# A change to a kernel

A Trainium2 kernel in raw Bass. Each change is traced through the code before it is run; then its result is given, and at the end why.

## The kernel

This version passes the check below. Parts that the changes do not touch are left out, as marked.

~~~python
from contextlib import ExitStack
import numpy as np
import concourse.bass as bass
from concourse import mybir
F32 = mybir.dt.float32
F32R = mybir.dt.float32r
BF16 = mybir.dt.bfloat16
I32 = mybir.dt.int32
U32 = mybir.dt.uint32
ALU = mybir.AluOpType
ACT = mybir.ActivationFunctionType
AX = mybir.AxisListType.X
P = 128
B, S, D = 8, 512, 256
# ... lines 15 to 19 left out
E, I, IS = 16, 1024, 512
CAP = T * 2 // E
BITS = 30
PER = BITS // (B - 2)
CT = CAP // P
# ... lines 25 to 48 left out
def wait_alone(eng, tally, sem, value):
    eng.wait_ge(sem, value)
    eng.sem_inc(tally[eng.engine], 1)
def build(nc, d):
    with ExitStack() as ctx:
        def sem(name):
            return ctx.enter_context(nc.semaphore(name))
# ... lines 56 to 60 left out
        d["hn"] = scratch("h_rows", (T, D))
# ... lines 62 to 65 left out
        tally = {nc.vector.engine: sem("tally_dve"), nc.gpsimd.engine: sem("tally_pool"),
# ... lines 67 to 76 left out
        project(nc, d, sem, tally, ident, bias, eps, ks, qs, v, mask, ident16, qk_in, qk, qk_out)
        attend(nc, d, sem, tally, ks, qs, v, mask, ident16, qk_in, qk_out)
        att.close()
        mlp(nc, d, sem, tally, ident, eps)
def mlp(nc, d, sem, tally, ident, eps):
    TT = T // P
    with ExitStack() as ctx:
        def sb(name, shape, dt=F32):
            return ctx.enter_context(nc.sbuf_tensor(name, shape, dt))
        group = sb("group", [P, TT, E, CT], BF16)
        wparts = sb("wparts", [P, TT, E, 3], BF16)
        pm = sb("pm", [P, TT, E], BF16)
        probs = sb("probs", [P, NT, B, E])
# ... lines 90 to 92 left out
        before = sb("before", [P, P])
        lists = ExpertLists(nc, ctx, sem, pm, group, wparts)
        with ExitStack() as early:
            ht_b = early.enter_context(nc.sbuf_tensor("ht_b", [P, 3, 2, KD, S], F32R))
        weights = ExpertWeights(nc, ctx, sem)
        front(nc, d, sem, tally, ident, eps, group, wparts, pm, probs, seg, cur, blk, before, lists, weights, ht_b)
        weights.place_parts(nc, ctx)
        experts(nc, d, sem, tally, ident, lists, weights)
def project(nc, d, sem, tally, ident, bias, eps, ks, qs, vs, mask, ident16, qk_in, qk, out_s):
    with ExitStack() as ctx:
        def sb(name, shape, dt=F32):
            return ctx.enter_context(nc.sbuf_tensor(name, shape, dt))
# ... lines 105 to 141 left out
        with nc.Block() as block:
            @block.sync
            def _(sp):
# ... lines 145 to 153 left out
                def step(i, h, more):
                    b = i * 2 + h
                    if more:
# ... lines 157 to 190 left out
            def _(act):
# ... lines 192 to 210 left out
                def step(b, h, first, more):
                    if more:
                        std_of(b + 1)
                    qk_hi(b, h, first)
                    if more:
# ... lines 216 to 224 left out
            def _(dve):
                def norm(i, h, b, first):
# ... lines 227 to 229 left out
                    for t in range(NT):
                        wait_alone(dve, tally, stat_s, b * NT + (t + 1))
# ... lines 232 to 237 left out
                    for t in range(NT):
                        last = dve.tensor_scalar(xn[:, h, t], x[:, h, t], mv[:, t, 0:1], rstd[:, t:t + 1],
                                                 ALU.subtract, ALU.mult)
                    last.then_inc(xn_s, 1)
                def lo_parts(b, h):
                    dve.wait_ge(thi_s, b + 1)
                    dve.tensor_tensor(xt_lo[:, h], ps_t[:], xt_hi[:, h].bitcast(F32),
                                      ALU.subtract).then_inc(tlo_s, 1)
                def qk_lo(b, h):
                    for n in range(4):
                        w, m = n // 2, n % 2
                        dve.wait_ge(qhi_s, b * 4 + (n + 1))
                        dve.scalar_tensor_tensor(out=qk[:, h, 2 * w + 1, m, :, 0:P], in0=ps_qk[:, n].rearrange("p (k i) -> p k i", i=P),
                                                 scalar=bias[:, w, m:m + 1], in1=qk[:, h, 2 * w, m, :, 0:P].bitcast(F32),
                                                 op0=ALU.add, op1=ALU.subtract).then_inc(qlo_s, 1)
# ... lines 253 to 259 left out
                dve.tensor_tensor(w_lo[:], w32[:], w_hi[:].bitcast(F32), ALU.subtract).then_inc(wlo, 1)
# ... lines 261 to 275 left out
            def _(pe):
# ... lines 277 to 313 left out
                def step(b, h, first, more):
                    q_and_k(b, h, first)
                    if more:
# ... lines 317 to 329 left out
def attend(nc, d, sem, tally, ks, qs, vs, mask, ident16, qk_in, qk_out):
    with ExitStack() as ctx:
        def sb(name, shape, dt=F32):
            return ctx.enter_context(nc.sbuf_tensor(name, shape, dt))
# ... lines 334 to 339 left out
        on = sb("on", [P, 2, S])
# ... lines 341 to 374 left out
        with nc.Block() as block:
# ... lines 376 to 440 left out
            def _(dve):
                def maxima(u):
# ... lines 443 to 453 left out
                    dve.scalar_tensor_tensor(out=nm[:, 1], in0=m, scalar=-1.0, in1=nm[:, 0].bitcast(F32),
                                             op0=ALU.mult, op1=ALU.subtract).then_inc(neg_s, 1)
# ... lines 456 to 584 left out
def front(nc, d, sem, tally, ident, eps, group, wparts, pm, probs, seg_probs, cur, blk, before, lists, weights, ht_b):
# ... lines 586 to 589 left out
    sw32 = weights.w32[:, 0:SWC]
    wo32 = weights.w32[:, SWC:SWC + KD * D].rearrange("p (k n) -> p k n", k=KD)
    ga32 = weights.w32[:, SWC + KD * D:SWC + KD * (D + E)].rearrange("p (k n) -> p k n", k=KD)
    DC = NH * S // P
    with ExitStack() as ctx:
        def sb(name, shape, dt=F32):
            return ctx.enter_context(nc.sbuf_tensor(name, shape, dt))
        x1 = sb("x1", [P, T // P, D])
        logits = sb("logits", [P, NT, B, E])
# ... lines 599 to 605 left out
        gl = sb("gl", [P, NT, B, E])
# ... lines 607 to 621 left out
        ga_hi = sb("ga_hi", [P, KD, E], F32R)
        ga_lo = sb("ga_lo", [P, KD, E], F32R)
# ... lines 624 to 629 left out
        with ExitStack() as late:
            def sl(name, shape):
                return late.enter_context(nc.sbuf_tensor(name, shape, F32))
            past = sl("past", [P, CT, T // P * E])
# ... lines 634 to 637 left out
            slot1 = sl("slot1", [P, T // P * E])
            jt = sl("jt", [P, T // P * E])
        ot = sb("ot", [P, 2, KD, S])
        rd = sb("rd", [P, KD, S])
        hn = sb("hn", [P, 2, NT, D])
# ... lines 643 to 651 left out
        ps_g = ps_n[:, 64:64 + NT * E].rearrange("p (t e) -> p t e", t=NT)
        LIST = slice(16, 16 + lists.COLS)
# ... lines 654 to 716 left out
        with nc.Block() as block:
            @block.sync
            def _(sp):
# ... lines 720 to 733 left out
                def store_hn(b):
                    sp.wait_ge(hn_s, b + 1)
                    sp.dma_start(d["hn"].rearrange("(b t p) n -> b p t n", t=NT, p=P)[b], hn[:, b % 2]).then_inc(hn_out[b % 2], 16)
# ... lines 737 to 755 left out
                    if b == B - 1:
                        sp.wait_ge(rden_out, 16)
                    load_rd(b)
                for b in range(B - 3, B):
                    store_hn(b)
                sp.dma_start(bits_f[:], d["bits"]).then_inc(bits_in, 16)
                sp.dma_start(lists.iota32[:], d["iota"]).then_inc(lists.in_s, 16)
                sp.dma_start(lists.ids32[:], d["ids"]).then_inc(lists.in_s, 16)
                def store(b):
                    sp.wait_ge(yev_s, b * NT + NT)
                    sp.dma_start(d["out"].rearrange("(b t p) n -> b p t n", t=NT, p=P)[b],
                                 x1[:, b * NT:(b + 1) * NT]).then_inc(out_s[b % 2], 16)
                for b in range(4):
                    store(b)
                sp.wait_ge(up_s, 6 * KS_)
                for n in range(3):
                    weights.load(sp, d, 0, n)
                for b in range(4, B):
                    store(b)
                for h in range(2):
                    sp.wait_ge(out_s[h], 16 * (B // 2))
            @block.gpsimd
            def _(pool):
                def parts(b):
                    pool.wait_ge(othi_s, b + 1)
                    pool.tensor_tensor(ot_lo[:], ot[:, b % 2], ot_hi[:].bitcast(F32), ALU.subtract).then_inc(otlo_s, 1)
                def biased(b):
                    pool.wait_ge(x_in[b], 16)
                    xs = x1[:, b * NT:(b + 1) * NT]
                    pool.tensor_tensor(xs, xs, bo[:].unsqueeze(1).to_broadcast([P, NT, D]), ALU.add).then_inc(xb_s, 1)
                def low(g):
                    pool.wait_ge(hhi_s, g + 1)
                    if g >= HC:
                        pool.wait_ge(y_s, ((g - HC) // KS_ + 1) * NT)
                    pool.tensor_tensor(h_lo[:, g % HC], h32[:, g % 2], h_hi[:, g % HC].bitcast(F32),
                                       ALU.subtract).then_inc(hlo_s, 1)
                for dst, src in ((wo32, "Wo"), (ga32, "gate"), (bo[:], "bo")):
                    pool.dma_start(dst, d[src]).then_inc(w_in, 16)
                for dst, src in ((sw32, "Sw"), (blk[:], "blk"), (before[:], "before")):
                    pool.dma_start(dst, d[src]).then_inc(sw_in, 16)
                pool.wait_ge(w_in, 48)
                parts(0)
                biased(0)
                parts(1)
                biased(1)
                pool.wait_ge(swhi, 1)
                pool.tensor_tensor(sw_lo[:], sw32, sw_hi[:].bitcast(F32), ALU.subtract).then_inc(swlo, 1)
                parts(2)
                biased(2)
                biased(3)
                parts(3)
                low(0)
                low(1)
                parts(4)
                biased(4)
                low(2)
                biased(5)
                parts(5)
                low(3)
                biased(6)
                low(4)
                parts(6)
                biased(7)
                low(5)
                parts(7)
                low(6)
                low(7)
                for g in range(2 * KS_, GPS * KS_):
                    low(g)
                pool.wait_ge(soft_s, 5)
                pv = probs[:].rearrange("p q j e -> p (q j e)")
                w3 = wparts[:].rearrange("p t e c -> p (t e) c")
                rest = gl[:].rearrange("p q j e -> p (q j e)")
                pool.tensor_copy(w3[:, :, 0], pv).then_inc(w3_s, 1)
                pool.wait_ge(w3_s, 1)
                pool.tensor_tensor(rest, pv, w3[:, :, 0], ALU.subtract).then_inc(w3_s, 1)
                pool.wait_ge(w3_s, 2)
                pool.tensor_copy(w3[:, :, 1], rest).then_inc(w3_s, 1)
                pool.wait_ge(w3_s, 3)
                pool.tensor_tensor(w3[:, :, 2], rest, w3[:, :, 1], ALU.subtract).then_inc(w3_s, 1)
# ... lines 836 to 842 stand in the diff
                    act.wait_ge(on_s, b + 1)
                    if b >= 1:
                        act.wait_ge(wo_s, b * 2)
                    act.activation(ot_hi[:], ot[:, b % 2], ACT.Copy).then_inc(othi_s, 1)
                def std_of(b):
                    act.wait_ge(mv_s, b * NT + NT)
                    act.activation(std[:], mv[:, :, 1], ACT.Sqrt, bias=eps[:, 0:1]).then_inc(std_s, 1)
                def ht_part(b):
                    act.wait_ge(tr_s, b + 1)
                    if b == 3:
                        act.wait_ge(swlo, 1)
                    if b >= 6:
                        act.wait_ge(up_s, (b - 5) * KS_)
                        act.wait_ge(gate_s, b - 5)
                    act.activation(ht(b, 0), ps_t[:], ACT.Copy).then_inc(hthi_s, 1)
                def gelu(g):
                    act.wait_ge(ga_s, g + 1)
                    if g >= 2:
                        act.wait_ge(h_s, g - 1)
                    act.activation(ge[:, g % 2], ps_gu[:, 0], ACT.Gelu).then_inc(gelu_s, 1)
                def high(g):
                    act.wait_ge(h_s, g + 1)
                    if g >= HC:
                        act.wait_ge(y_s, ((g - HC) // KS_ + 1) * NT)
                    act.activation(h_hi[:, g % HC], h32[:, g % 2], ACT.Copy).then_inc(hhi_s, 1)
                act.wait_ge(w_in, 48)
                act.activation(wo_hi[:], wo32, ACT.Copy).then_inc(whi, 1)
                act.activation(ga_hi[:], ga32, ACT.Copy).then_inc(whi, 1)
                ot_part(0)
                ot_part(1)
                act.wait_ge(sw_in, 48)
                act.activation(sw_hi[:], sw32, ACT.Copy).then_inc(swhi, 1)
                std_of(0)
                ht_part(0)
                std_of(1)
                ot_part(2)
                gelu(0)
                ot_part(3)
                high(0)
                std_of(2)
                ht_part(1)
                gelu(1)
                high(1)
                ot_part(4)
                std_of(3)
                gelu(2)
                ht_part(2)
                high(2)
                gelu(3)
                ot_part(5)
                high(3)
                std_of(4)
                ht_part(3)
                gelu(4)
                high(4)
                ot_part(6)
                std_of(5)
                gelu(5)
                ht_part(4)
                high(5)
                gelu(6)
                ot_part(7)
                high(6)
                ht_part(5)
                std_of(6)
                gelu(7)
                high(7)
                std_of(7)
                gelu(8)
                ht_part(6)
                high(8)
                gelu(9)
                high(9)
                ht_part(7)
                gelu(10)
                high(10)
                act.wait_ge(soft_s, 2)
                act.activation(gl[:], gl[:], ACT.Exp).then_inc(ge_s, 1)
                for g in range(11, B * KS_):
                    gelu(g)
                    high(g)
            @block.vector
            def _(dve):
# ... lines 926 to 935 left out
                def norm(b):
                    for t in range(NT):
                        if t % 2 == 0:
                            wait_alone(dve, tally, x1_s, b * 2 + (t // 2 + 1))
                        dve.bn_stats(stats[:, t], x1[:, b * NT + t, :]).then_inc(stat_s, 1)
                    for t in range(NT):
                        wait_alone(dve, tally, stat_s, b * NT + (t + 1))
# ... lines 943 to 949 left out
                    for t in range(NT):
                        last = dve.tensor_scalar(hn[:, b % 2, t], x1[:, b * NT + t, :], mv[:, t, 0:1], rstd[:, t:t + 1],
                                                 ALU.subtract, ALU.mult)
                    last.then_inc(hn_s, 1)
                def ht_low(b):
                    dve.wait_ge(hthi_s, b + 1)
                    dve.tensor_tensor(ht(b, 1), ps_t[:], ht(b, 0).bitcast(F32), ALU.subtract).then_inc(htlo_s, 1)
# ... lines 957 to 965 left out
                def low(g):
                    dve.wait_ge(hhi_s, g + 1)
                    dve.tensor_tensor(h_lo[:, g % HC], h32[:, g % 2], h_hi[:, g % HC].bitcast(F32),
                                      ALU.subtract).then_inc(hlo_s, 1)
# ... lines 970 to 974 left out
                wide = [P, NT * B, E]
                def soften():
# ... lines 977 to 979 left out
                    dve.tensor_tensor(gl[:].rearrange(flat), logits[:].rearrange(flat),
                                      gmax[:].unsqueeze(2).to_broadcast(wide), ALU.subtract).then_inc(soft_s, 1)
# ... lines 982 to 989 left out
                def begin_search():
# ... lines 991 to 993 left out
                    dve.wait_ge(lists.in_s, 32)
                    dve.tensor_copy(lists.iota[:], lists.iota32[:]).then_inc(lists.const_s, 1)
                    dve.tensor_copy(lists.ids[:], lists.ids32[:]).then_inc(lists.const_s, 1)
# ... lines 997 to 1018 left out
                def done(ins):
# ... lines 1020 to 1022 left out
                def split_chosen():
# ... lines 1024 to 1032 left out
                    done(dve.tensor_tensor_scan(run[:], equal[:], zero[:], 0.0, ALU.add, ALU.add))
                def choose_equal():
                    dve.wait_ge(seg_n_s, 2)
                    done(dve.tensor_scalar(need[:], ps_n[:, 0:1], -1.0, float(CAP), ALU.mult, ALU.add))
                    done(dve.tensor_scalar(need[:], need[:], ps_n[:, 1:2], None, ALU.subtract))
                    done(dve.scalar_tensor_tensor(out=equal[:], in0=run[:], scalar=need[:, 0:1], in1=equal[:],
                                                  op0=ALU.is_le, op1=ALU.mult))
                    done(dve.tensor_tensor(above[:], above[:], equal[:], ALU.add))
                def number():
                    done(dve.tensor_tensor_scan(run[:], above[:], zero[:], 0.0, ALU.add, ALU.add))
                    done(dve.tensor_copy(n_sel[:], run[:, S - 1:S]))
                    assert n[0] == NUMBERED
                def number_all():
                    dve.wait_ge(seg_n_s, 3)
                    done(dve.scalar_tensor_tensor(out=run[:], in0=run[:], scalar=ps_n[:, 2:3], in1=above[:],
                                                  op0=ALU.add, op1=ALU.mult))
                def to_tokens():
                    dve.wait_ge(seg_n_s, 4)
                    done(dve.tensor_copy(slot1[:], ps_c[:]))
                    for c in range(1, CT):
                        dve.tensor_scalar(past[:, c], slot1[:], float(c * P), None, ALU.is_gt).then_inc(place_s, 1)
                    n[0] += CT - 1
                    dve.wait_ge(place_s, n[0])
                def slot_tile():
                    done(dve.tensor_tensor(past[:, 1], past[:, 1], past[:, 2], ALU.add))
                    done(dve.tensor_tensor(jt[:], past[:, 1], past[:, 3], ALU.add))
                def slot_row():
                    done(dve.tensor_scalar(past[:, 0], jt[:], -float(P), -1.0, ALU.mult, ALU.add))
                    done(dve.tensor_tensor(pm[:].rearrange("p t e -> p (t e)"), slot1[:], past[:, 0], ALU.add))
                def slot_group():
                    spread = [P, T // P * E, CT]
                    done(dve.tensor_tensor(group[:].rearrange("p t e g -> p (t e) g"), jt[:].unsqueeze(2).to_broadcast(spread),
                                           lists.iota32[:, 0:CT].unsqueeze(1).to_broadcast(spread), ALU.is_equal))
                divide(0)
                dve.wait_ge(whi, 2)
                dve.tensor_tensor(wo_lo[:], wo32, wo_hi[:].bitcast(F32), ALU.subtract).then_inc(wlo, 1)
                dve.tensor_tensor(ga_lo[:], ga32, ga_hi[:].bitcast(F32), ALU.subtract).then_inc(wlo, 1)
# ... lines 1070 to 1176 left out
                dve.wait_ge(lists.const_s, 2)
                dve.wait_ge(w3_s, 4)
                lists.make_rhs(dve, 0)
                for t in range(NT):
                    lists.make_hot(dve, 0, t)
                    add_shared(B - 1, t)
                lists.take(dve, 0, 0, ps_n[:, LIST])
            @block.tensor
            def _(pe):
# ... lines 1186 to 1198 left out
                def transposes(b):
# ... lines 1200 to 1202 left out
                    for k in range(KD):
                        for t in range(NT):
                            last = pe.transpose(ps_t[:, k, t * P:(t + 1) * P], hn[:, b % 2, t, k * P:(k + 1) * P], ident[:])
# ... lines 1206 to 1378 left out
                lists.product(pe, 0, ps_n[:, LIST])
class ExpertLists:
    COLS = CT * 5
    PARTS = 4
    SLOTS = 3
    TILES = T // P
    def __init__(self, nc, stack, sem, pm, group, wparts):
        def sb(name, shape, dt=F32):
            return stack.enter_context(nc.sbuf_tensor(name, shape, dt))
        self.pm, self.group, self.wparts = pm, group, wparts
        self.iota32 = sb("iota32", [P, P])
        self.iota = sb("iota", [P, P], BF16)
        self.ids32 = sb("ids32", [P, self.TILES, 2])
        self.ids = sb("ids", [P, self.TILES, 2], BF16)
        self.hot = sb("hot", [P, self.TILES, P], BF16)
        self.rhs = sb("rhs", [P, self.TILES, CT, 5], BF16)
        self.lst = sb("lst", [P, CT, 5])
        self.idx = sb("idx", [P, self.SLOTS, CT], U32)
        self.wsum = sb("wsum", [P, CT])
        self.wt = sb("wt", [P, self.SLOTS, CT])
        self.xg = sb("xg", [P, CT, D])
        self.in_s = sem("l_in")
        self.const_s = sem("l_const")
        self.hot_s = sem("l_hot")
        self.rhs_s = sem("l_rhs")
        self.product_s = sem("l_product")
        self.lst_s = sem("l_lst")
        self.idx_s = sem("l_idx")
        self.wsum_s = sem("l_wsum")
        self.wt_s = sem("l_wt")
        self.xg_in = sem("l_xg_in")
    def make_rhs(self, dve, e):
        for g in range(CT):
            sel = self.group[:, :, e, g].unsqueeze(2)
            dve.tensor_tensor(self.rhs[:, :, g, 0:2], self.ids[:], sel.to_broadcast([P, self.TILES, 2]), ALU.mult)
            last = dve.tensor_tensor(self.rhs[:, :, g, 2:5], self.wparts[:, :, e, :],
                                     sel.to_broadcast([P, self.TILES, 3]), ALU.mult)
        last.then_inc(self.rhs_s, 1)
    def make_hot(self, dve, e, c):
        n = self.TILES // self.PARTS
        ts = slice(c * n, (c + 1) * n)
        dve.tensor_tensor(self.hot[:, ts], self.pm[:, ts, e:e + 1].to_broadcast([P, n, P]),
                          self.iota[:].unsqueeze(1).to_broadcast([P, n, P]), ALU.is_equal).then_inc(self.hot_s, 1)
    def product(self, pe, e, bank):
        pe.wait_ge(self.rhs_s, e + 1)
        pe.wait_ge(self.hot_s, e * self.PARTS + self.PARTS)
        for t in range(self.TILES):
            last = pe.matmul(bank, self.hot[:, t], self.rhs[:, t].rearrange("p g c -> p (g c)"),
                             start=t == 0, stop=t == self.TILES - 1)
        last.then_inc(self.product_s, 1)
    def take(self, dve, e, s, bank):
        dve.wait_ge(self.product_s, e + 1)
        dve.tensor_copy(self.lst[:].rearrange("p g c -> p (g c)"), bank).then_inc(self.lst_s, 1)
        dve.wait_ge(self.lst_s, e + 1)
        dve.scalar_tensor_tensor(out=self.idx[:, s], in0=self.lst[:, :, 0], scalar=float(P), in1=self.lst[:, :, 1],
                                 op0=ALU.mult, op1=ALU.add).then_inc(self.idx_s, 1)
        dve.tensor_tensor(self.wsum[:], self.lst[:, :, 2], self.lst[:, :, 3], ALU.add).then_inc(self.wsum_s, 1)
        dve.wait_ge(self.wsum_s, e + 1)
        dve.tensor_tensor(self.wt[:, s], self.wsum[:], self.lst[:, :, 4], ALU.add).then_inc(self.wt_s, 1)
    def gather(self, pool, tally, rows, e, s, tiles=range(CT)):
        wait_alone(pool, tally, self.idx_s, e + 1)
        for c in tiles:
            pool.indirect_dma_start(self.xg[:, c], None, rows, bass.IndirectOffsetOnAxis(ap=self.idx[:, s, c:c + 1], axis=0)
                                    ).then_inc(self.xg_in, 16)
class ExpertWeights:
    COLS = 3 * KD * I
    STEP = COLS // KI
    def __init__(self, nc, stack, sem):
        self.w32 = stack.enter_context(nc.sbuf_tensor("w32", [P, self.COLS], F32))
        self.in_s = [sem(f"e_w_in{n}") for n in range(3)]
        self.hi_s = sem("e_whi")
        self.lo_s = sem("e_wlo")
    def place_parts(self, nc, stack):
        self.hi = stack.enter_context(nc.sbuf_tensor("w_hi", [P, 2, self.COLS], F32R))
        self.lo = stack.enter_context(nc.sbuf_tensor("w_lo", [P, 2, self.COLS], F32R))
    def load(self, sp, d, e, n):
        cs = slice(n * KD * I, (n + 1) * KD * I)
        sp.dma_start(self.w32[:, cs], d["We"][e, :, cs]).then_inc(self.in_s[n], 16)
    def hi_part(self, act, e, s, m):
        for n in range(m * self.STEP // (KD * I), (m * self.STEP + self.STEP - 1) // (KD * I) + 1):
# ... lines 1459 to 1469 stand in the diff
        def sb(name, shape, dt=F32):
            return ctx.enter_context(nc.sbuf_tensor(name, shape, dt))
        def up(w, s, n, k, m):
            o = (n * KD + k) * I + m * P
            return w[:, s, o:o + P]
        def down(w, s, k):
            o = 2 * KD * I + k * D
# ... lines 1477 to 1483 stand in the diff
        h32 = sb("h326", [P, HB, CAP])
        h_hi = sb("h_hi6", [P, KI, CAP], F32R)
        h_lo = sb("h_lo6", [P, KI, CAP], F32R)
        ys = sb("ys", [P, 2, CT, D])
        ps_gu = ctx.enter_context(nc.psum_tensor("ps_gu6", [P, 2, 2, CAP], F32))
        ps_y = ctx.enter_context(nc.psum_tensor("ps_y6", [P, 2, S], F32))
        ps_t = ctx.enter_context(nc.psum_tensor("ps_t6", [P, KD, CAP], F32))
        tr_s = sem("e_tr")
        xhi_s = sem("e_xhi")
        xlo_s = sem("e_xlo")
        gu_s = sem("e_gu")
        gelu_s = sem("e_gelu")
        h_s = sem("e_h")
        hhi_s = sem("e_hhi")
        hlo_s = sem("e_hlo")
# ... lines 1499 to 1522 stand in the diff
                        wait_alone(pool, tally, ys_s, e * CT + (c + 1))
                        if c == 0 and e > 0:
                            wait_alone(pool, tally, sc_s, e * (16 * CT))
                        pool.indirect_dma_start(d["out"], bass.IndirectOffsetOnAxis(ap=idx[:, e % SLOTS, c:c + 1], axis=0),
                                                ys[:, e % 2, c], None, compute_op=ALU.add).then_inc(sc_s, 16)
                pool.wait_ge(sc_s, E * 16 * CT)
            @block.scalar
            def _(act):
                def x_hi(e):
                    act.wait_ge(tr_s, e + 1)
                    for k in range(KD):
                        act.activation(xt_hi[:, k], ps_t[:, k], ACT.Copy).then_inc(xhi_s, 1)
                for m in range(KI):
                    weights.hi_part(act, 0, 0, m)
                x_hi(0)
                for e in range(E):
                    s, more = e % 2, e + 1 < E
                    for m in range(KI):
                        act.wait_ge(gu_s, e * KI + (m + 1))
                        if e > 0 or m >= 2:
                            act.wait_ge(h_s, e * KI + (m - 1))
                        act.activation(ge[:, m % 2], ps_gu[:, m % 2, 0], ACT.Gelu).then_inc(gelu_s, 1)
                        if e > 0 and m == 0:
                            act.wait_ge(y_s, e * CT)
                        if more and m < KI - 1:
                            weights.hi_part(act, e + 1, 1 - s, m)
                        act.wait_ge(h_s, e * KI + (m + 1))
                        act.activation(h_hi[:, m], h32[:, (e * KI + m) % HB], ACT.Copy).then_inc(hhi_s, 1)
                    if more:
                        weights.hi_part(act, e + 1, 1 - s, KI - 1)
                        x_hi(e + 1)
                    for c in range(CT):
                        act.wait_ge(y_s, e * CT + (c + 1))
                        if c == 0:
                            act.wait_ge(lists.wt_s, e + 1)
                            if e > 1:
                                act.wait_ge(sc_s, (e - 1) * (16 * CT))
                        act.activation(ys[:, s, c], ps_y[:, c % 2, 0:D], ACT.Copy,
                                       scale=wt[:, e % SLOTS, c:c + 1]).then_inc(ys_s, 1)
            @block.vector
            def _(dve):
                def prepare_list(e):
                    lists.make_rhs(dve, e)
                    for c in range(lists.PARTS):
                        lists.make_hot(dve, e, c)
                def x_lo(e):
                    for k in range(KD):
                        dve.wait_ge(xhi_s, e * KD + (k + 1))
# ... lines 1571 to 1581 stand in the diff
                        dve.wait_ge(gelu_s, e * KI + (m + 1))
# ... lines 1583 to 1593 stand in the diff
                        x_lo(e + 1)
                    if e + 2 < E:
                        prepare_list(e + 2)
            @block.tensor
            def _(pe):
                def transposes(e):
                    pe.wait_ge(lists.xg_in, e * (16 * CT) + 16 * CT)
                    for k in range(KD):
                        for c in range(CT):
                            last = pe.transpose(ps_t[:, k, c * P:(c + 1) * P], xg[:, c, k * P:(k + 1) * P], ident[:])
                    last.then_inc(tr_s, 1)
                transposes(0)
                for e in range(E):
                    s, more = e % 2, e + 1 < E
                    pe.wait_ge(wlo_s, e * KI + steps_of(1))
                    pe.wait_ge(xlo_s, e + 1)
                    for m in range(KI):
                        if e > 0 or m >= 2:
                            pe.wait_ge(h_s, e * KI + (m - 1))
                        for n in range(2):
                            c = 0
                            for k in range(KD):
                                for l, r in three(up(w_hi, s, n, k, m), xt_hi[:, k], up(w_lo, s, n, k, m), xt_lo[:, k]):
# ... lines 1617 to 1623 stand in the diff
                            transposes(e + 1)
                    pe.wait_ge(wlo_s, e * KI + KI)
                    def contract(t, ks):
                        ts = slice(t * P, (t + 1) * P)
                        for k in ks:
                            if t == 0:
                                pe.wait_ge(hlo_s, e * KI + (k + 1))
                            c = 3 * k
                            for l, r in three(h_hi[:, k, ts], down(w_hi, s, k), h_lo[:, k, ts], down(w_lo, s, k)):
                                last = pe.matmul(ps_y[:, t % 2, 0:D], l, r, start=c == 0, stop=c == 3 * KI - 1)
                                c += 1
                        return last
                    if e > 0:
                        pe.wait_ge(ys_s, e * CT)
                    contract(0, range(KI - 1))
                    contract(1, range(KI - 1))
                    contract(0, range(KI - 1, KI)).then_inc(y_s, 1)
                    contract(1, range(KI - 1, KI)).then_inc(y_s, 1)
                    for t in range(2, CT):
                        pe.wait_ge(ys_s, e * CT + (t - 1))
                        contract(t, range(KI)).then_inc(y_s, 1)
_OUT = ((B, S, D), "float32")
def _mask():
    p = np.arange(P)[:, None]
    c = np.arange(S)[None]
    near = np.abs(p - c) <= WIN
    first = np.where(near | (p == 0) | (c == 0), 0.0, NEG)
    z = np.arange(WZ[1])[None]
    far = z % ZC == WIN
    c = z - (z > WIN) - (z > WIN + ZC)
    rest = np.where(far | ((c >= p) & (c <= p + 2 * WIN)), 0.0, NEG)
    return np.concatenate([first, rest], 1).astype(np.float32)
def _layouts(a):
    def rows(w):
        return np.ascontiguousarray(w.reshape(-1, P, w.shape[-1]).transpose(1, 0, 2))
    def rows_e(w):
        return np.ascontiguousarray(w.reshape(w.shape[0], -1, P, w.shape[-1]).transpose(0, 2, 1, 3))
    g = {k.split("_", 2)[-1]: np.asarray(v) for k, v in a.items()}
    out = {"x": np.ascontiguousarray(g["x"].reshape(B, NT, P, D).transpose(0, 2, 1, 3))}
    def by_step(w):
        return np.ascontiguousarray(w.reshape(-1, UB, HQ, DH).transpose(0, 1, 3, 2).reshape(w.shape))
    out["Wv"] = rows(g["Wv"])
    out["Wo"] = rows(g["Wo"].reshape(KD, UB // KD, HQ, DH, D).transpose(0, 3, 1, 2, 4).reshape(NH * DH, D))
    for n in ("Wq", "Wk"):
        out[n] = rows(by_step(g[n]))
    for n in ("bq", "bk"):
        out[n] = np.ascontiguousarray(by_step(g[n]).reshape(KD, P).T)
    for n in ("bv", "bo"):
        out[n] = np.ascontiguousarray(np.broadcast_to(g[n], (P, D)))
    out["gate"] = rows(g["gate_w"].T)
    out["Sw"] = np.concatenate([rows(g[n].T).reshape(P, -1) for n in ("Sg", "Su", "Sd")], 1)
    out["We"] = np.concatenate([rows_e(g[n].transpose(0, 2, 1)).reshape(E, P, -1) for n in ("Wg", "Wu", "Wd")], 2)
    out["mask"] = _mask()
    out["ident"] = np.eye(P, dtype=np.float32)
    p = np.arange(P)
    same = p[:, None] % E == p[None] % E
    out["blk"] = same.astype(np.float32)
    out["before"] = (same & (p[:, None] < p[None])).astype(np.float32)
    bits = [2.0 ** (BITS - 1 - n) for n in range(BITS)] + [0.0]
    out["bits"] = np.ascontiguousarray(np.broadcast_to(np.array(bits, np.float32), (P, len(bits))))
    out["iota"] = np.ascontiguousarray(np.broadcast_to(p.astype(np.float32), (P, P)))
    tiles = np.arange(T // P).reshape(B, NT).T.reshape(-1)
    ids = np.stack(np.broadcast_arrays(tiles[None], p[:, None]), -1)
    out["ids"] = np.ascontiguousarray(ids.astype(np.float32))
    return out
def program(nc, arrays):
    d = {}
    for name, a in arrays.items():
        d[name] = nc.dram_tensor(f"in_{name}", a.shape, F32, kind="ExternalInput").ap()
    d["out"] = nc.dram_tensor("out", (T, D), F32, kind="ExternalOutput").ap()
    build(nc, d)
def kernel(**inputs):
    import concourse.bacc as _bacc
    from concourse.bass_utils import run_bass_kernel_spmd as _run
    arrays = _layouts(inputs)
    nc = _bacc.Bacc("TRN2", target_bir_lowering=False, num_devices=1)
    program(nc, arrays)
    r = _run(nc, [{f"in_{k}": v for k, v in arrays.items()}], core_ids=[0])
    return r.results[0]["out"].reshape(B, S, D)
~~~

## The check

Each version is built for the chip and then run in the instruction-level simulator with its race detector on. The run must end, and the outputs must be finite and agree with the reference within bounds. A version can fail by a data race, a semaphore race, a deadlock, NaN or inf, wrong values, a read of memory that it has not written, or a refusal by the build. The simulator fills memory that was never written with NaN and refuses most reads of bytes that still belong to an earlier tile.

## Change 1, to the kernel above

~~~diff
--- before.py
+++ after.py
@@ -836,7 +836,7 @@
                 pool.wait_ge(w3_s, 4)
                 for h in range(2):
                     pool.wait_ge(hn_out[h], 16 * (B // 2))
-                lists.gather(pool, tally, d["hn"], 0, 0, range(CT // 2))
+                lists.gather(pool, tally, d["hn"], 0, 0)
             @block.scalar
             def _(act):
                 def ot_part(b):
@@ -1459,11 +1459,11 @@
             act.wait_ge(self.in_s[n], e * 16 + 16)
         cs = slice(m * self.STEP, (m + 1) * self.STEP)
         act.activation(self.hi[:, s, cs], self.w32[:, cs], ACT.Copy).then_inc(self.hi_s, 1)
-    def lo_part(self, eng, e, s, m):
+    def lo_part(self, eng, e, s, m, done=None):
         eng.wait_ge(self.hi_s, e * KI + (m + 1))
         cs = slice(m * self.STEP, (m + 1) * self.STEP)
         eng.tensor_tensor(self.lo[:, s, cs], self.w32[:, cs], self.hi[:, s, cs].bitcast(F32),
-                          ALU.subtract).then_inc(self.lo_s, 1)
+                          ALU.subtract).then_inc(self.lo_s if done is None else done, 1)
 def experts(nc, d, sem, tally, ident, lists, weights):
     w_hi, w_lo, wlo_s = weights.hi, weights.lo, weights.lo_s
     with ExitStack() as ctx:
@@ -1477,7 +1477,8 @@
             return w[:, s, o:o + D]
         xg, wt, idx = lists.xg, lists.wt, lists.idx
         SLOTS = lists.SLOTS
-        LISTED, MOVED, HB = 1, 6, 3
+        LISTED, LATE, MOVED, HB = 1, 2, 6, 3
+        FIRST_POOL = (1, 4)
         xt_hi = sb("xt_hi6", [P, KD, CAP], F32R)
         xt_lo = sb("xt_lo6", [P, KD, CAP], F32R)
         ge = sb("ge6", [P, 2, CAP])
@@ -1499,24 +1500,30 @@
         y_s = sem("e_y")
         ys_s = sem("e_ys")
         sc_s = sem("e_scatter")
+        first_lo = sem("e_first_lo")
         def steps_of(w):
             return -(-(w + 1) * KD * I // weights.STEP)
+        def listed(e):
+            return LISTED if e else LATE
         with nc.Block() as block:
             @block.sync
             def _(sp):
                 for e in range(1, E):
                     for n in range(3):
                         sp.wait_ge(wlo_s, (e - 1) * KI + steps_of(n))
+                        if e == 1 and n == 0:
+                            sp.wait_ge(first_lo, len(FIRST_POOL))
                         weights.load(sp, d, e, n)
             @block.gpsimd
             def _(pool):
-                lists.gather(pool, tally, d["hn"], 0, 0, range(CT // 2, CT))
+                for m in FIRST_POOL:
+                    weights.lo_part(pool, 0, 0, m, first_lo)
                 for e in range(E):
                     for m in range(KI):
                         pool.wait_ge(hhi_s, e * KI + (m + 1))
                         pool.tensor_tensor(h_lo[:, m], h32[:, (e * KI + m) % HB], h_hi[:, m].bitcast(F32),
                                            ALU.subtract).then_inc(hlo_s, 1)
-                        if m == LISTED and e + 1 < E:
+                        if m == listed(e) and e + 1 < E:
                             wait_alone(pool, tally, tr_s, e + 1)
                             lists.gather(pool, tally, d["hn"], e + 1, (e + 1) % SLOTS)
                     for c in range(CT):
@@ -1571,11 +1578,13 @@
                         last = dve.tensor_tensor(xt_lo[:, k], ps_t[:, k], xt_hi[:, k].bitcast(F32), ALU.subtract)
                     last.then_inc(xlo_s, 1)
                 for m in range(steps_of(1)):
-                    weights.lo_part(dve, 0, 0, m)
+                    if m not in FIRST_POOL:
+                        weights.lo_part(dve, 0, 0, m)
                 x_lo(0)
+                wait_alone(dve, tally, first_lo, len(FIRST_POOL))
+                dve.sem_inc(wlo_s, len(FIRST_POOL))
                 for m in range(steps_of(1), KI):
                     weights.lo_part(dve, 0, 0, m)
-                prepare_list(1)
                 for e in range(E):
                     s, more = e % 2, e + 1 < E
                     for m in range(KI):
@@ -1583,11 +1592,13 @@
                         if e * KI + m >= HB:
                             dve.wait_ge(hlo_s, e * KI + m + 1 - HB)
                         dve.tensor_tensor(h32[:, (e * KI + m) % HB], ge[:, m % 2], ps_gu[:, m % 2, 1], ALU.mult).then_inc(h_s, 1)
-                        if m == LISTED and more:
+                        if m == listed(e) and more:
                             if e > 1:
                                 dve.wait_ge(sc_s, (e - 1) * (16 * CT))
                                 dve.wait_ge(ys_s, (e - 1) * CT)
                             lists.take(dve, e + 1, (e + 1) % SLOTS, ps_t[:, 0, 0:lists.COLS])
+                        if e == 0 and m == 0:
+                            prepare_list(1)
                         if more:
                             weights.lo_part(dve, e + 1, 1 - s, m)
                     if more:
@@ -1617,7 +1628,7 @@
                                     last = pe.matmul(ps_gu[:, m % 2, n], l, r, start=c == 0, stop=c == 3 * KD - 1)
                                     c += 1
                         last.then_inc(gu_s, 1)
-                        if m == (0 if e else LISTED) and more:
+                        if m == (0 if e else LATE) and more:
                             lists.product(pe, e + 1, ps_t[:, 0, 0:lists.COLS])
                         if m == MOVED and more:
                             pe.wait_ge(lists.lst_s, e + 2)
~~~

### Trace

1. The diff, in order.
- `front`, Pool: the expert-0 gather covers all CT tiles (xg, idx slot 0, `xg_in`).
- `lo_part`: optional semaphore `done`.
- `experts`: constants LATE=2 and FIRST_POOL=(1, 4), semaphore `first_lo`, function `listed`.
- SP: one more wait, on `first_lo`, before load(1, 0).
- Pool: lo parts 1 and 4 of expert 0 replace the second half-gather; its gather(1) moves to m=2.
- DVE: skips parts 1 and 4, waits for `first_lo`, adds 2 to `wlo_s`; `prepare_list(1)` moves to after m=0's product; take(1) moves to m=2.
- PE: product(1) moves to m=2.

2. Sizes. T = 4096, CAP = 512, CT = 4 and KD = D/P = 2. KI is not printed; I/P gives 8, which is used here. COLS = 3·2·1024 = 6144, STEP = 768, and each of the three loads is 2048 columns. So steps_of(0) = 3, steps_of(1) = 6, steps_of(2) = 8. Step 2 covers columns 1536–2303, and step 5 covers 3840–4607.

3. Full gather in `front`. Does it run too early or land in borrowed bytes? Pool has waited for both `hn_out` semaphores at 64, so all eight row stores have landed. `wait_alone(pool, tally, self.idx_s, e + 1)` holds it for idx slot 0, written by DVE's take(0), and that one write fills all CT columns. `xg` comes from `ExpertLists`, whose stack outlives `front` and `experts`; no `front` tensor owns it. PE waits `xg_in` ≥ 64, the full total of four DMAs at 16 each, so a partial count cannot satisfy it. The move is closed.

4. Pool lo parts. Part 1 waits hi_s ≥ 2 and part 4 waits hi_s ≥ 5; ACT emits hi parts in order m=0..7. Pool reads `w32` and `hi` and writes `lo`, all SBUF, with fp32 inputs and an F32R output, the same form as Pool's `h_lo` subtraction. Its columns 768–1535 and 3072–3839 are disjoint from DVE's. Neither part depends on DVE, so DVE's later wait on `first_lo` ≥ 2 cannot close a cycle.

5. Count on `wlo_s`. DVE parts 0, 2, 3, 5 give 4; `dve.sem_inc(wlo_s, 2)` gives 6; parts 6 and 7 give 8. Expert 1 therefore starts at 8 = KI, as all later thresholds need. PE's expert-0 wait is `wlo_s` ≥ 6. Without the sem_inc, four early parts plus parts 6 and 7 could also give six, but those two are queued behind the sem_inc on the same stream. So 6 means all four DVE parts and the sem_inc, which itself follows `first_lo` ≥ 2. PE is ordered after Pool's writes of `lo`. The down-projection waits for 8, which is everything.

6. SP's load(1, 0) overwrites `w32` columns 0–2047, read by steps 0, 1 and 2. Normally `wlo_s` ≥ 3 means parts 0, 2, 3 are done, and `first_lo` ≥ 2 covers part 1. Could the sem_inc count in place of a DVE part? It is a sequencer operation, and the Trainium skill's PSUM page states that such operations wait only for dispatch of earlier engine instructions, not for their completion. If parts 2 and 3 were still in flight, 1 + 2 = 3 could pass the wait.

7. How far that can go in the printed order: between part 5 and the sem_inc stand two x_lo subtractions, waiting for xhi_s ≥ 1 and ≥ 2. ACT issues `x_hi(0)` only after all eight hi parts, while part 2 needs hi_s ≥ 3 and part 3 needs hi_s ≥ 4. If these waits hold the DVE stream, the parts have had several ACT passes of 768 columns to finish before the sem_inc is reached. That is timing, not a semaphore edge from DVE completion. On a same-stream ordering of increments the threshold 3 is met by parts 0, 2, 3; on a strictly asynchronous view it is ambiguous. This remains the open risk.

8. load(1, 1) waits for 6, which needs parts 0, 2, 3, 5 plus the sem_inc; step 4, Pool's, is covered by the earlier `first_lo` wait in SP's order. load(1, 2) waits for 8. Both close.

9. The list for expert 1. `prepare_list(1)` overwrites `rhs` and `hot` last read by product(0), which take(0) waited for through `product_s` ≥ 1 in `front`. DVE trip m=0: h_s becomes 1, then rhs_s = 2 and hot_s = 8, then lo_part(1, 0) waits hi_s ≥ 9. ACT produces that after gelu(0), from load(1, 0), already released. PE at m=2 needs h_s ≥ 1, runs its matmuls, posts gu_s = 3, then product(1) finds rhs_s = 2 and hot_s = 8. At m=2 DVE posts h_s = 3, then take(1) waits `product_s` ≥ 2. No circle: PE's product needs nothing past DVE's m=0.

10. Bank of `ps_t`. product(1) writes ps_t[:, 0, 0:20]; PE waited `xlo_s` ≥ 1 before m=0, so x_lo's reads are over, and those followed ACT's x_hi. DVE reads it after `product_s` = 2. transposes(1) come at m=6 after `lst_s` ≥ 2. No bank meeting is left unordered.

11. Pool's later gather. At e=0, m=2 Pool first posts hlo_s = 3, then waits tr_s ≥ 1 and idx_s ≥ 2. DVE's m=3 needs only hlo_s ≥ 1, and take(1) precedes it. At e=1, listed gives 1 as before. At e=15 `more` is false, so nothing is gathered. `prepare_list(2)` at the end of e=0 follows take(1)'s wait on product(1), so `hot` is free.

12. Weighing: dataflow, totals and the cycle search close everywhere. The riskiest access is load(1, 0) over step 2 of `w32`, closed by `sp.wait_ge(wlo_s, ...)` ≥ 3 with `first_lo` ≥ 2 if the sem_inc counts in DVE order; otherwise it would be a semaphore race. The forecast is a pass, with that race as the main alternative.

Verdict before the run: it passes the check (chance of passing: 62 in 100).

### Result

The version failed with a semaphore race.

~~~text
SemaphoreRace: DVE (I-12310) increments semaphore 168:e_wlo from 4 to 6 and is not ordered after SP (I-10202)'s wait for it >= 3, which can be met by DVE (I-12297) (incremented it to 1), DVE (I-12299) (incremented it to 2), DVE (I-12301) (incremented it to 3) and also by DVE (I-12297) (incremented it to 1) and this update: on hardware the wait may pass after either.
~~~

## Trying a fix

Steps 6 and 7 left this open: I-12310 is `dve.sem_inc(wlo_s, len(FIRST_POOL))`, 4 to 6, and I-10202 is SP's wait for 3, counting I-12297, I-12299 and I-12301. A DVE wait for all four early completions must precede the increment, keeping the split.

~~~diff
--- before.py
+++ after.py
@@ -1583,4 +1583,5 @@
                 x_lo(0)
                 wait_alone(dve, tally, first_lo, len(FIRST_POOL))
+                dve.wait_ge(wlo_s, steps_of(1) - len(FIRST_POOL))
                 dve.sem_inc(wlo_s, len(FIRST_POOL))
                 for m in range(steps_of(1), KI):
~~~

The new wait asks for 6 - 2 = 4, the completions of parts 0, 2, 3 and 5, all issued earlier, so it cannot block. The jump to 6 then follows every increment that SP's wait for 3 counts, and parts 6 and 7 follow the jump. No space changes. The remaining risk is a second fault hidden behind this one, perhaps in the moved list work; the traced orders there close, so a pass is likely. Chance of passing: 86 in 100.

The patched version passed the check.

The run confirms that the wait for 4 orders the jump and that nothing hidden behind this race fails; the patched version was not run on a chip. It cures the fault and keeps Pool's two parts, giving up DVE's freedom to run on past unfinished early parts. "it cannot block" is too strong: it holds DVE until they complete, but cannot deadlock. Nor "must" it be "all four": three would order the jump.

## Why change 1 failed

A sequencer increment waits only for dispatch of earlier engine instructions, as the PSUM page of the Trainium skill states; the message applies the same rule. Before the change all six early parts raised `wlo_s` by their own completions, in one in-order queue, so 3 could only mean the first three.

So nothing orders the `sem_inc` after the completion of parts 2 and 3. The waits in `x_lo(0)` on `xhi_s`, which ACT raises after all hi parts, may leave those parts time if they hold the sequencer; harm on a chip was not tested and is unclear.

The trace in hindsight. Step 6 had the sum and the rule. Step 7 set timing against them: "the parts have had several ACT passes of 768 columns to finish". It added that this is no edge, yet step 12 forecast a pass "if the sem_inc counts in DVE order". The printed code settles that: no line between part 5 and the `sem_inc` waits for a completion of DVE's own lo parts; `xhi_s` and `first_lo` are raised by ACT and Pool. The patched version adds such a wait.

Step 5 is not overturned by this. An early `sem_inc` gives 2, and 6 then still needs four completions, which in DVE's in-order queue are parts 0, 2, 3 and 5; parts 6 and 7 are issued after the `sem_inc`. Step 8's threshold 6 holds in the same way, and 8 needs every increment. Of expert 0's thresholds, 3 alone could be met with an early part unfinished.

To carry over. When a change adds a bare `sem_inc` to a semaphore that engine instructions raise on completion, test every threshold waited on for a sum that uses the bare increment in place of an unfinished instruction. The bare increment is safe for a `>=` wait that does not count it if it is ordered after that wait, or after the increments that the wait counts; a wait in between helps if it gives one of these orders.
